# A change to a kernel

A Trainium2 kernel in raw Bass for eight cores. Each change is traced through the code before it is run; then its result is given, and at the end why.

## The inputs

From the reference program:

~~~python
kernel_name = 'mk_sandwich_d1_jaxref_2048_3e9a0f'
def setup_inputs(seed: int = 0):
    np.random.seed(seed)
    _w = jnp.asarray
    def _L0_attn_setup():
        import jax, jax.numpy as jnp
        import numpy as np
        B, T, D_MODEL = (4, 2048, 2048)
        NUM_HEADS, HEAD_SIZE = (16, 128)
        MODEL_SIZE = 2048
        key = jax.random.key(seed)
        ks = jax.random.split(key, 9)
        s = 0.02 / np.sqrt(D_MODEL)
        so = 0.02 / np.sqrt(NUM_HEADS * HEAD_SIZE)
        return {'query': jax.random.normal(ks[0], (B, T, D_MODEL), jnp.float32), 'w_q': jax.random.normal(ks[1], (D_MODEL, NUM_HEADS * HEAD_SIZE), jnp.float32) * s, 'b_q': jnp.zeros((NUM_HEADS * HEAD_SIZE,), jnp.float32), 'w_k': jax.random.normal(ks[2], (D_MODEL, NUM_HEADS * HEAD_SIZE), jnp.float32) * s, 'b_k': jnp.zeros((NUM_HEADS * HEAD_SIZE,), jnp.float32), 'w_v': jax.random.normal(ks[3], (D_MODEL, NUM_HEADS * HEAD_SIZE), jnp.float32) * s, 'b_v': jnp.zeros((NUM_HEADS * HEAD_SIZE,), jnp.float32), 'w_o': jax.random.normal(ks[4], (NUM_HEADS * HEAD_SIZE, MODEL_SIZE), jnp.float32) * so, 'b_o': jnp.zeros((MODEL_SIZE,), jnp.float32)}
    _L0_attn_in = _L0_attn_setup()
    def _L0_ffn_setup():
        import jax, jax.numpy as jnp
        import numpy as np
        ZERO_POINT = 128.0
        def _dequant(wq, scale):
            return (wq.astype(jnp.float32) - ZERO_POINT) * scale[:, None]
        key = jax.random.key(seed)
        ks = jax.random.split(key, 7)
        H, I = (2048, 8192)
        B, S = (2, 2048)
        hidden_state = jax.random.normal(ks[0], (B, S, H), dtype=jnp.float32)
        gate_w = jax.random.randint(ks[1], (I, H), 0, 256, dtype=jnp.int32)
        up_w = jax.random.randint(ks[2], (I, H), 0, 256, dtype=jnp.int32)
        down_w = jax.random.randint(ks[3], (H, I), 0, 256, dtype=jnp.int32)
        gate_scale = jax.random.uniform(ks[4], (I,), dtype=jnp.float32) * 0.02
        up_scale = jax.random.uniform(ks[5], (I,), dtype=jnp.float32) * 0.02
        down_scale = jax.random.uniform(ks[6], (H,), dtype=jnp.float32) * 0.02
        return {'hidden_state': hidden_state, 'gate_w': gate_w, 'gate_scale': gate_scale, 'up_w': up_w, 'up_scale': up_scale, 'down_w': down_w, 'down_scale': down_scale}
    _L0_ffn_in = _L0_ffn_setup()
    _d = {
        "L0_attn_query": _L0_attn_in["query"],
        "L0_attn_w_q": _L0_attn_in["w_q"],
        "L0_attn_b_q": _L0_attn_in["b_q"],
        "L0_attn_w_k": _L0_attn_in["w_k"],
        "L0_attn_b_k": _L0_attn_in["b_k"],
        "L0_attn_w_v": _L0_attn_in["w_v"],
        "L0_attn_b_v": _L0_attn_in["b_v"],
        "L0_attn_w_o": _L0_attn_in["w_o"],
        "L0_attn_b_o": _L0_attn_in["b_o"],
        "L0_ffn_gate_w": _L0_ffn_in["gate_w"],
        "L0_ffn_gate_scale": _L0_ffn_in["gate_scale"],
        "L0_ffn_up_w": _L0_ffn_in["up_w"],
        "L0_ffn_up_scale": _L0_ffn_in["up_scale"],
        "L0_ffn_down_w": _L0_ffn_in["down_w"],
        "L0_ffn_down_scale": _L0_ffn_in["down_scale"],
    }
    _x0 = _d["L0_attn_query"]
    _d["L0_attn_query"] = jax.random.normal(jax.random.fold_in(jax.random.key(seed), 1), (8, 4096, 2048), dtype=_x0.dtype)
    del _x0
    return _d
~~~

## The kernel

This version passes the check below. Parts that the changes do not touch are left out, as marked.

~~~python
import numpy as np
from contextlib import ExitStack
import concourse.bass as bass
import concourse.mybir as mybir
from concourse.bass_utils import run_bass_kernel_spmd
F32 = mybir.dt.float32
BF16 = mybir.dt.bfloat16
I32 = mybir.dt.int32
AF = mybir.ActivationFunctionType
ALU = mybir.AluOpType
AX = mybir.AxisListType
T = 4096
D = 2048
NH = 16
FF = 8192
NC = D // 128
NI = FF // 128
NG = T // 512
NT = T // 128
NS = NH * NG
EPS = 1e-5
QSCALE = float(1.0 / np.sqrt(128.0))
SHIFT = 35.0
NCONV = 384
NB = 8
LN_EXP = "natural_log_exp_and_others"
def units(s):
    return 2 * (s % NG) + 2 if 0 <= s < NS else 0
UBASE = [0]
# ... lines 30 to 108 stand in the diff
    bv_h = dram("bv", [128, NH], F32, "ExternalInput")
    bo_h = dram("bo", [D], F32, "ExternalInput")
    wgi_h = dram("wg", [NI, 128, NC, 128], I32, "ExternalInput")
    wui_h = dram("wu", [NI, 128, NC, 128], I32, "ExternalInput")
    wdi_h = dram("wd", [4, 16, 128, 4, 512], I32, "ExternalInput")
# ... lines 114 to 134 left out
    with ctx:
# ... lines 136 to 141 left out
        XT = region(131072)
        KV = region(20480)
        QB = region(3072)
        VB = region(2048)
        WB = region(16384)
        ST = region(12288)
        CV = region(4096)
# ... lines 149 to 153 left out
        OB = region(2048)
        SQ = region(2048)
        def sb(name, free, dt, at):
            return nc.alloc_sbuf_tensor_at(name, [128] + list(free), dt, offset=at)
        def small(name, n, dt=F32):
            size = n * (2 if dt == BF16 else 4)
            return sb(name, [n], dt, region((size + 31) // 32 * 32))
        xT = [sb(f"xT{g}", [NC, 512], BF16, XT + 16384 * g) for g in range(NG)]
        kb = [sb(f"k{i}", [512], BF16, KV + 1024 * i) for i in range(10)]
        vb = [sb(f"v{i}", [512], BF16, KV + 1024 * (19 - i)) for i in range(10)]
        qb = [sb(f"q{i}", [512], BF16, QB + 1024 * i) for i in range(3)]
# ... lines 165 to 170 left out
        hi_t = sb("lhi", [512], BF16, HL)
        lo_t = sb("llo", [512], BF16, HL + 1024)
        oraw = sb("oraw", [512], F32, OR)
        lr = sb("lr", [512], F32, LR)
# ... lines 175 to 181 stand in the diff
        og = [sb(f"og{i}", [NH, 512], BF16, XT + 65536 + 16384 * i) for i in range(2)]
        bo_t = sb("bo_t", [D], F32, XT + 98304)
        xr = [sb(f"xr{i}", [D], F32, XT + 98304 + 8192 * (1 + i)) for i in range(2)]
        osb = [sb("osb0", [D], F32, XT + 98304 + 24576), sb("osb1", [D], F32, KV)]
        x1t = [sb(f"x1t{i}", [D], F32, KV + 8192 * (1 + i)) for i in range(2)]
# ... lines 187 to 193 stand in the diff
        XB = [PB, KV + 32768]
        xb = [sb(f"xb{i}", [4, NC, 128], BF16, XB[i]) for i in range(2)]
        xs = [[sb(f"xs{i}{j}", [D], F32, XB[i] + 8192 * j) for j in range(2)]
# ... lines 197 to 204 left out
        ident = small("ident", 128, BF16)
        mask2 = small("mask2", 256, BF16)
        ones = small("ones", 128, BF16)
# ... lines 208 to 210 left out
        zero_t = small("zero_t", 1)
        bq_t = small("bq_t", NH)
        bk_t = small("bk_t", NH)
        bv_t = small("bv_t", NH)
# ... lines 215 to 221 stand in the diff
        mv = [sc[:, 2 * n:2 * n + 2] for n in range(4)]
# ... lines 223 to 229 stand in the diff
        ps_r = [E(nc.psum_tensor(f"ps_r{n}", [128, 512], F32)) for n in range(2)]
        bank = [ps_s[0][:, 0:512], ps_s[0][:, 512:1024],
                ps_s[1][:, 0:512], ps_s[1][:, 512:1024],
                ps_o[:], ps_m[:], ps_r[0][:], ps_r[1][:]]
        ps_mb = ps_m[:].bitcast(BF16)
        ps_rb = [ps_r[n][:].bitcast(BF16) for n in range(2)]
        def sem(name):
            return E(nc.semaphore(name))
        const = sem("const")
        io_rdy = sem("io_rdy")
        cst_ld = sem("cst_ld")
        pe_s, pe_pv, pe_it, pe_ms = sem("pe_s"), sem("pe_pv"), sem("pe_it"), sem("pe_ms")
        pe_w, pe_tr = sem("pe_w"), sem("pe_tr")
        pe_g, pe_u, pe_d = sem("pe_g"), sem("pe_u"), sem("pe_d")
        ac_exp, ac_ev, ac_or, ac_vt = sem("ac_exp"), sem("ac_ev"), sem("ac_or"), sem("ac_vt")
        ac_sl, ac_sq, ac_ln, ac_lr = sem("ac_sl"), sem("ac_sq"), sem("ac_ln"), sem("ac_lr")
        ac_rl, ac_rs, ac_xn, ac_cv = sem("ac_rl"), sem("ac_rs"), sem("ac_xn"), sem("ac_cv")
# ... lines 247 to 259 stand in the diff
        o_st = [sem(f"o_st{n}") for n in range(2)]
        wo_ld = sem("wo_ld")
        og_ld = [sem(f"og_ld{n}") for n in range(2)]
        bo_ld = sem("bo_ld")
        xr_ld = [sem(f"xr_ld{n}") for n in range(2)]
        x1_st = [sem(f"x1_st{n}") for n in range(2)]
        x2_st = [sem(f"x2_st{n}") for n in range(2)]
        wgu_ld = [sem(f"wgu_ld{n}") for n in range(6)]
        wd_ld = [sem(f"wd_ld{n}") for n in range(8)]
        ds_ld = sem("ds_ld")
        xb_ld = [sem(f"xb_ld{n}") for n in range(2)]
        xs_ld = [sem(f"xs_ld{n}") for n in range(4)]
        out_st = [sem(f"out_st{n}") for n in range(4)]
        block = E(nc.Block())
# ... lines 274 to 280 stand in the diff
            return 2 * ((b + tt // 2) % 2) + tt % 2
        XS_USE = {}
        for b_ in range(NB):
# ... lines 284 to 289 left out
        def _(t):
            def score(u, s, n):
                g = s % NG
# ... lines 293 to 299 stand in the diff
                def key(kt):
                    return kb[(k0 + kt // 4) % 10][:, kt % 4 * 128:kt % 4 * 128 + 128]
                if n < 2 * g:
                    for j in range(2):
                        ins = t.matmul(dst[:, 512 * j:512 * j + 512], lhsT=key(2 * n + j),
                                       rhs=q[:], start=True, stop=True)
                elif n == 2 * g:
# ... lines 307 to 310 left out
                    ins = t.matmul(dst[:, 640:1024], lhsT=key(4 * g + 1),
                                   rhs=q[:, 128:512], start=True, stop=True)
                else:
                    ins = t.matmul(dst[:, 0:256], lhsT=key(4 * g + 2), rhs=q[:, 256:512],
                                   start=True, stop=True)
                ins.then_inc(pe_s, 1)
            def pv(u, s, n):
                g = s % NG
                k0 = s - g
                if n < 2 * g:
                    t.wait_ge(ac_exp, u + 1)
# ... lines 322 to 330 left out
                if n < 2 * g:
                    for j in range(2):
                        ins = t.matmul(ps_o[:], lhsT=val(2 * n + j),
                                       rhs=p[:, 512 * j:512 * j + 512],
                                       start=(n == 0 and j == 0), stop=False)
                elif n == 2 * g:
# ... lines 337 to 340 left out
                    ins = t.matmul(ps_o[:, 128:512], lhsT=val(4 * g + 1),
                                   rhs=p[:, 640:1024], start=False, stop=False)
                else:
# ... lines 344 to 400 stand in the diff
                    ins.then_inc(pe_ms, 1)
                elif kind == "L":
                    misc_free(f)
                    t.wait_ge(dv_hl, f[1] + 1)
                    t.matmul(ps_m[:], lhsT=ones[:], rhs=hi_t[:], start=True, stop=False)
# ... lines 406 to 420 stand in the diff
                for n, sl in enumerate(SLOTS[s]):
                    attn = 0 <= s < NS
                    if attn:
                        u = UBASE[s] + n
# ... lines 425 to 462 left out
            for b in range(NB):
# ... lines 464 to 487 left out
                for c in range(4):
                    bk4 = bset(b + c + 1)
                    for icq in range(16):
                        di = (4 * b + c) * 16 + icq
                        t.wait_ge(wd_ld[di % 8], 16 * (di // 8 + 1))
                        for kk in range(4):
# ... lines 494 to 496 left out
                            for tt in range(4):
                                if ic == 0:
# ... lines 499 to 504 left out
                                    else:
                                        t.wait_ge(ac_tr, 2 * NT)
                                ins = t.matmul(bk4[tt],
# ... lines 508 to 510 left out
                        ins.then_inc(pe_d, 1)
        @block.scalar
        def _(a):
            def rstd(n, c, seen):
                a.wait_ge(dv_ag, seen)
                a.activation(out=rs_c[c], in_=mv[c][:, 1:2], func=AF.Ln, bias=eps_t[:],
                             scale=1.0).then_inc(ac_rl, 1)
                a.wait_ge(ac_rl, n)
                a.activation(out=rs_c[c], in_=rs_c[c], func=AF.Exp, bias=zero_t[:],
                             scale=-0.5).then_inc(ac_rs, 1)
            def ln_rstd(i):
                if i >= 2:
                    a.wait_ge(ac_xn, i - 1)
                rstd(i + 1, i % 2, i + 1)
# ... lines 525 to 534 stand in the diff
                a.wait_ge(pe_s, u + 1)
                if u >= 3:
                    a.wait_ge(pe_pv, u - 2)
                    a.wait_ge(dv_l, u - 2)
                if n == 0:
# ... lines 540 to 546 stand in the diff
                    a.wait_ge(dv_ob, s)
                a.copy(out=oraw[:], in_=ps_o[:]).then_inc(ac_or, 1)
            def filler(f):
                kind = f[0]
# ... lines 551 to 566 stand in the diff
                        j = ITEM[f[:2]]
                        a.wait_ge(pe_it, j + 1)
# ... lines 569 to 575 stand in the diff
                        elif kind == "K":
                            a.activation(out=kb[p % 10][:], in_=src, func=AF.Identity,
                                         bias=bk_t[:, h:h + 1], scale=1.0
                                         ).then_inc(ac_ev, 1)
                        else:
                            a.activation(out=vT[p % 2][:], in_=src, func=AF.Identity,
                                         bias=bv_t[:, h:h + 1], scale=1.0
                                         ).then_inc(ac_ev, 1)
                elif kind == "VT":
# ... lines 585 to 590 stand in the diff
                    a.wait_ge(ac_sl, q + 1)
                    a.activation(out=bb_c, in_=bb_c, func=AF.Exp, bias=zero_t[:],
                                 scale=0.5).then_inc(ac_sq, 1)
                elif kind == "L":
                    s = f[1]
                    a.wait_ge(pe_ms, MISC[f] + 1)
                    a.activation(out=lr[:], in_=ps_m[:], func=AF.Ln, bias=zero_t[:],
                                 scale=1.0).then_inc(ac_ln, 1)
                    a.wait_ge(ac_ln, s + 1)
                    a.activation(out=lr[:], in_=lr[:], func=AF.Exp, bias=zero_t[:],
                                 scale=-1.0).then_inc(ac_lr, 1)
                elif kind == "CV" and f[1] % 2 == 0:
# ... lines 603 to 606 left out
                    a.activation(out=cvt[0][:], in_=stg[k % 3][:], func=AF.Copy,
                                 bias=-128.0, scale=1.0).then_inc(ac_cv, 1)
# ... lines 609 to 673 left out
            for b in range(NB):
                bk4 = bset(b)
                for ic in range(NI):
# ... lines 677 to 680 left out
                    a.activation(out=sg[ic % 2][:], in_=bk4[2 * (ic % 2)], func=AF.Silu,
                                 bias=zero_t[:], scale=gs_t[:, ic:ic + 1]
# ... lines 683 to 690 left out
            block_rstd(NB - 1)
            for tt in range(4):
                block_norm(NB - 1, tt)
# ... lines 694 to 705 stand in the diff
            def nmr(n, c):
                v.wait_ge(ac_rs, n)
                v.scalar_tensor_tensor(out=nm_c[c], in0=mv[c][:, 0:1], scalar=-1.0,
                                       in1=rs_c[c], op0=ALU.mult, op1=ALU.mult
                                       ).then_inc(dv_nm, 1)
            def row_sum(u, s, n):
# ... lines 712 to 715 left out
                if n < 2 * g:
                    v.wait_ge(ac_exp, u + 1)
# ... lines 718 to 723 left out
                elif n == 2 * g:
# ... lines 725 to 738 left out
                    v.tensor_tensor(out=acc[:, 896:1024], in0=acc[:, 896:1024],
                                    in1=p[:, 512:640], op=ALU.add).then_inc(dv_l, 1)
                else:
                    v.wait_ge(dv_mk, 2 * s + 2)
                    v.wait_ge(dv_l, u)
                    v.tensor_tensor(out=acc[:, 256:512], in0=acc[:, 256:512],
                                    in1=p[:, 0:256], op=ALU.add).then_inc(dv_l, 1)
            def row_fold(s):
                v.wait_ge(dv_l, UBASE[s + 1])
                v.tensor_tensor(out=acc[:, 0:512], in0=acc[:, 0:512],
                                in1=acc[:, 512:1024], op=ALU.add).then_inc(dv_t, 1)
                v.wait_ge(dv_t, 3 * s + 2)
                if s >= 1:
                    v.wait_ge(pe_ms, MISC[("L", s - 1)] + 1)
# ... lines 753 to 756 left out
            def mask(u, s, n):
                p = pb[u % 3]
                v.wait_ge(ac_exp, u + 1)
                if n == 2 * (s % NG):
                    v.tensor_tensor(out=p[:, 512:768], in0=p[:, 512:768], in1=mask2[:],
                                    op=ALU.mult)
                v.tensor_tensor(out=p[:, 0:128], in0=p[:, 0:128], in1=mask2[:, 0:128],
# ... lines 764 to 770 stand in the diff
                v.wait_ge(ac_or, s + 1)
                if s >= 2:
# ... lines 773 to 779 stand in the diff
                    if half == 0:
# ... lines 781 to 838 stand in the diff
                    v.wait_ge(c_ld[k % 3], 16 * (k // 3 + 1))
                    if k >= 3:
                        v.wait_ge(c_st[1], 16 * (k // 2))
# ... lines 842 to 852 left out
            v.tensor_scalar(out=bq_t[:], in0=bq_t[:], scalar1=QSCALE, scalar2=None,
                            op0=ALU.mult, op1=ALU.bypass).then_inc(const, 1)
            ln_stats(0)
            nmr(1, 0)
            for s in STEPS:
                for n, sl in enumerate(SLOTS[s]):
                    if 0 <= s < NS:
                        u = UBASE[s] + n
                        row_sum(u, s, n)
                        if n + 1 < units(s):
                            if n + 1 >= 2 * (s % NG):
                                mask(u + 1, s, n + 1)
                        else:
                            if s + 1 < NS and (s + 1) % NG == 0:
# ... lines 867 to 873 stand in the diff
                w = 4 * i + n
                v.wait_ge(pe_w, w + 1)
                if n == 0 and i >= 1:
                    v.wait_ge(dv_ag, NT + 2 * i - 1)
# ... lines 878 to 880 left out
                v.tensor_tensor(out=part, in0=bank[n], in1=bo_t[:, 512 * n:512 * n + 512],
                                op=ALU.add).then_inc(dv_w, 1)
                v.wait_ge(dv_w, w + 1)
                ins = v.bn_stats(out=stats[2][:, 6 * n:6 * n + 6], in_=part)
                if n == 3:
                    ins.then_inc(dv_st, 1)
                    v.wait_ge(dv_st, NT + 2 * i + 1)
                    if i >= 1:
                        v.wait_ge(dv_nm, NT + 2 * i - 1)
# ... lines 890 to 953 left out
            for b in range(NB):
                bk4 = bset(b)
                for ic in range(NI):
# ... lines 957 to 959 left out
                    v.scalar_tensor_tensor(out=hT[:, ic, :], in0=bk4[2 * (ic % 2) + 1],
                                           scalar=us_t[:, ic:ic + 1], in1=sg[ic % 2][:],
                                           op0=ALU.mult, op1=ALU.mult).then_inc(dv_h, 1)
# ... lines 963 to 967 left out
                if b == 0:
                    v.wait_ge(ds_ld, 16)
                    for n in range(2):
                        v.wait_ge(x1_st[n], 16 * (NT // 2))
# ... lines 972 to 978 left out
        def _(g):
            def w_load(wi):
                g.dma_start(out=wb[wi % 4][:], in_=w_h[wi % 3][wi // 3]
# ... lines 982 to 1022 stand in the diff
            def xb_load(b):
                for n in range(2):
                    g.wait_ge(x2_st[n], 16 * (2 * b + 2))
# ... lines 1026 to 1028 left out
            def xs_load(b, tt):
                sl = xs_slot(b, tt)
                g.dma_start(out=xs[sl // 2][sl % 2][:], in_=x1_h[4 * b + tt]
                            ).then_inc(xs_ld[sl], 16)
            def out_store(b, tt):
                sl = xs_slot(b, tt)
                i = 4 * b + tt
                g.wait_ge(dv_xa, i + 1)
                g.dma_start(out=out_h[128 * i:128 * i + 128, :], in_=xs[sl // 2][sl % 2][:]
                            ).then_inc(out_st[sl], 16)
# ... lines 1039 to 1041 left out
            for n in range(2):
                g.wait_ge(c_st[n], 16 * (NCONV // 2))
            for n in range(2):
                g.wait_ge(x2_st[n], 16 * (NT // 2))
# ... lines 1046 to 1075 left out
        def _(q):
            for dst, src in ((bq_t, bq_h), (bk_t, bk_h), (bv_t, bv_h), (gs_t, gs_h),
                             (us_t, us_h)):
# ... lines 1079 to 1088 stand in the diff
                else:
                    q.wait_ge(dv_cv, k // 2 + 1)
            def c_load(k):
# ... lines 1092 to 1099 left out
            q.wait_ge(ac_xn, NT)
# ... lines 1101 to 1107 left out
            def xr_load(i):
                if i < 2:
                    q.wait_ge(pe_it, ITEM[("V", NS - 2 + i)] + 1)
# ... lines 1111 to 1121 left out
            def wgu_load(gi):
                k, m = gi // 2, gi % 2
                if gi >= 6:
                    q.wait_ge(pe_g if m == 0 else pe_u, k - 2)
                q.dma_start(out=wgu[gi % 6][:], in_=(wg_h if m == 0 else wu_h)[k % NI]
                            ).then_inc(wgu_ld[gi % 6], 16)
# ... lines 1128 to 1134 left out
            for i in range(NT):
                x1_store(i)
                if i + 2 < NT:
                    xr_load(i + 2)
                if i >= 2:
                    x2_store(i - 2)
# ... lines 1141 to 1151 stand in the diff
            for di in range(8):
                wd_load(di)
            for b in range(NB):
                for j in range(2 * NI):
                    gi = 2 * NI * b + j + 6
                    if gi < 2 * NI * NB:
                        wgu_load(gi)
                for j in range(64):
                    di = 64 * b + j + 8
                    if di < 64 * NB:
                        wd_load(di)
    return nc
def _prep_inputs(
# ... lines 1165 to 1202 left out
~~~

## The check

Each version is built for the chip and then run in the instruction-level simulator with its race detector on. The run must end, and the outputs must be finite and agree with the reference within bounds. A version can fail by a data race, a semaphore race, a deadlock, NaN or inf, wrong values, a read of memory that it has not written, or a refusal by the build. The simulator fills memory that was never written with NaN and refuses most reads of bytes that still belong to an earlier tile.

## Change 1, to the kernel above

~~~diff
--- before.py
+++ after.py
@@ -30,79 +30,99 @@
 for _s in range(NS):
     UBASE.append(UBASE[-1] + units(_s))
 NU = UBASE[NS]
-def conv_items(s):
-    lo, hi = 6, 127
-    if s < lo or s > hi:
-        return range(0)
-    n = hi - lo + 1
-    return range((s - lo) * NCONV // n, (s - lo + 1) * NCONV // n)
-def fillers(s):
-    p = s + 2
+PACE = [(0, 2.3), (5, 3.32), (11, 4.35), (19, 5.35), (72, 10.3)]
+PACE_END = [(0, 2.3), (5, 3.32), (11, 4.35), (19, 5.35), (54, 8.3), (72, 8.4)]
+def begun(h, t):
+    pace = PACE_END if h == NH - 1 else PACE
+    for (t0, f0), (t1, f1) in zip(pace, pace[1:]):
+        if t <= t1:
+            return NG * h + f0 + (f1 - f0) * (t - t0) / (t1 - t0)
+def filler_block(p):
     out = []
-    if 0 <= p < NG:
+    if p == 0:
         for i in range(4):
-            out += [("TR", 4 * p + i, 0), ("TR", 4 * p + i, 1)]
-    if p < NS:
-        for dc in range(NC):
-            if dc == 8 and s + 1 >= 0:
-                out.append(("VT", s + 1))
-            out.append(("Q", p, dc))
-        for dc in range(NC):
-            if dc == 4 and s - 1 >= 0:
-                out.append(("L", s - 1))
-            if dc == 10:
-                out.append(("NQ", p))
-            out.append(("K", p, dc))
-        for dc in range(NC):
-            if dc == 10:
-                out.append(("NK", p))
-            out.append(("V", p, dc))
-    else:
-        if s + 1 < NS:
-            out.append(("VT", s + 1))
-        out.append(("L", s - 1))
+            out += [("TR", i, 0), ("TR", i, 1)]
+    kqv = [(k, p, dc) for k in "KQV" for dc in range(NC)] if p < NS else [("", p, 0)]
+    for n, f in enumerate(kqv):
+        if p >= 1:
+            if n == 0:
+                out.append(("RQ", p - 1))
+            if n == 4 or p == NS:
+                out.append(("SR", p - 1))
+            if n == 6 or p == NS:
+                out.append(("VT", p - 1))
+            if n == 10 or p == NS:
+                out.append(("MH", p - 1))
+        if n == 20:
+            out.append(("SK", p))
+        if n == 28:
+            out.append(("NK", p))
+        if n == 32:
+            out.append(("RK", p))
+        if n == 36:
+            out.append(("SQ", p))
+        if n == 44:
+            out.append(("NQ", p))
+        if p < NS:
+            out.append(f)
+        if p < NG - 1 and n % 6 == 2:
+            i = 4 * (p + 1) + n // 12
+            out.append(("TR", i, n // 6 % 2))
     return out
-def slots(s):
-    n = max(units(s), 1)
-    out = [[] for _ in range(n)]
-    fl = fillers(s)
-    for k, f in enumerate(fl):
-        out[k * n // len(fl)].append(f)
-    cv = list(conv_items(s))
-    for k, c in enumerate(cv):
-        out[(2 * k + 1) * n // (2 * len(cv))].append(("CV", c))
+def deal():
+    line = []
+    for p in range(NS + 1):
+        blk = filler_block(p)
+        line += [(p + 0.25 * k / len(blk) if p == NS else p + k / len(blk), f)
+                 for k, f in enumerate(blk)]
+    out = {-1: [[]]}
+    at = 0
+    while line[at][0] < begun(0, 0):
+        out[-1][0].append(line[at][1])
+        at += 1
+    cv = 0
+    for s in range(NS):
+        h, g = s // NG, s % NG
+        n_slots = units(s)
+        out[s] = []
+        for n in range(n_slots):
+            sl = []
+            if n == 1 and s >= 1:
+                sl.append(("L", s - 1))
+            goal = begun(h, g * g + g + n + 1)
+            while at < len(line) and line[at][0] < goal:
+                sl.append(line[at][1])
+                at += 1
+            if n == min(2, n_slots - 1) and s >= 1:
+                sl.append(("OB", s - 1))
+            u = UBASE[s] + n
+            while cv < NCONV and u >= 46 and cv * 1092 < (u - 46) * NCONV:
+                sl.append(("CV", cv))
+                cv += 1
+            out[s].append(sl)
+    out[NS] = [[("L", NS - 1), ("OB", NS - 1)]]
     return out
-STEPS = list(range(-2, NS + 1))
-SLOTS = {s: slots(s) for s in STEPS}
+SLOTS = deal()
+STEPS = list(range(-1, NS + 1))
+IN_ORDER = [f for s in STEPS for sl in SLOTS[s] for f in sl]
 ITEM = {}
-EV_ACT = {}
-EV_DVE = {}
-for _s in STEPS:
-    for _sl in SLOTS[_s]:
-        for _f in _sl:
-            if _f[0] == "TR":
-                ITEM[_f] = len(ITEM)
-                if _f[2] == 0:
-                    EV_ACT[_f] = len(EV_ACT) + 1
-                else:
-                    EV_DVE[_f] = len(EV_DVE) + 1
-            elif _f[0] in "QKV" and _f[-1] == NC - 1:
-                ITEM[_f[:2]] = len(ITEM)
-                EV_ACT[_f[:2]] = len(EV_ACT) + 1
-ITEM_AT = {j: f for f, j in ITEM.items()}
+for _f in IN_ORDER:
+    if _f[0] in "KQV" and _f[-1] == NC - 1:
+        ITEM[_f[:2]] = len(ITEM)
 MISC = {}
-for _s in STEPS:
-    for _sl in SLOTS[_s]:
-        for _f in _sl:
-            if _f[0] in ("VT", "L", "NQ", "NK"):
-                MISC[_f] = len(MISC)
+for _f in IN_ORDER:
+    if _f[0] in ("VT", "L", "NQ", "NK", "TR"):
+        MISC[_f] = len(MISC)
 MISC_AT = {j: f for f, j in MISC.items()}
+XBUF = [i % 3 if i < 27 else (i - 27) % 2 for i in range(NT)]
+XUSE = [XBUF[:i].count(XBUF[i]) for i in range(NT)]
+XPREV = [max([j for j in range(i) if XBUF[j] == XBUF[i]], default=None) for i in range(NT)]
 def build():
     nc = bass.Bass("TRN2", target_bir_lowering=False)
     def dram(name, shape, dt, kind):
         return nc.dram_tensor(name, shape, dt, kind=kind).ap()
     x_h = dram("x", [T, D], F32, "ExternalInput")
-    w_h = [dram(n, [NH, 128, NC, 128], F32, "ExternalInput") for n in ("wq", "wk", "wv")]
+    w_h = [dram(n, [NH, 128, NC, 128], F32, "ExternalInput") for n in ("wk", "wq", "wv")]
     wo_h = dram("wo", [NH, 128, D], F32, "ExternalInput")
     bq_h = dram("bq", [128, NH], F32, "ExternalInput")
     bk_h = dram("bk", [128, NH], F32, "ExternalInput")
@@ -175,7 +195,8 @@
         ob = [sb(f"ob{i}", [512], BF16, OB + 1024 * i) for i in range(2)]
         sqq = sb("sqq", [512], BF16, SQ)
         sqk = sb("sqk", [512], BF16, SQ + 1024)
-        xin = [sb(f"xin{i}", [D], F32, ST + 8192 * i) for i in range(2)]
+        xin = [sb(f"xin{i}", [D], F32, at) for i, at in
+               enumerate((ST, ST + 8192, XT + 16384 * 7 + 8192))]
         xn_a = [sb(f"xn{i}", [D], BF16, XT + 16384 * 7 + 4096 * i) for i in range(2)]
         xn_b = sb("xnb", [D], BF16, KV + 8 * 1024)
         wo_t = sb("wo_t", [NH, D], BF16, XT)
@@ -187,7 +208,9 @@
         xn2 = [sb(f"xn2{i}", [D], BF16, KV + 24576 + 4096 * i) for i in range(2)]
         x2t = [sb(f"x2t{i}", [D], BF16, KV + 32768 + 4096 * i) for i in range(2)]
         hT = sb("hT", [NI, 512], BF16, XT)
-        wgu = [sb(f"wgu{i}", [NC, 128], BF16, XT + 65536 + 4096 * i) for i in range(6)]
+        wgu = [sb(f"wgu{i}", [NC, 128], BF16,
+                  XT + 65536 + 4096 * i if i < 4 else KV + 50176 + 4096 * (i - 4))
+               for i in range(6)]
         ds_t = sb("ds_t", [D], F32, XT + 90112)
         wdp = [sb(f"wdp{i}", [4, 512], BF16, XT + 98304 + 4096 * i) for i in range(8)]
         dsb = [sb(f"dsb{i}", [D], F32, KV + 8192 * i) for i in range(4)]
@@ -215,7 +238,7 @@
         gs_t = small("gs_t", NI)
         us_t = small("us_t", NI)
         st_t = small("st", 96)
-        sc = small("sc", 24)
+        sc = small("sc", 25)
         def cell(n):
             return sc[:, n:n + 1]
         stats = [st_t[:, 24 * n:24 * n + 24] for n in range(4)]
@@ -223,7 +246,7 @@
         rs_c = [cell(8 + n) for n in range(4)]
         nm_c = [cell(12 + n) for n in range(4)]
         nq_c, nk_c, km_c, pr_c, bb_c = [cell(16 + n) for n in range(5)]
-        mh_c = [cell(21), cell(22)]
+        mh_c = [cell(21 + n) for n in range(4)]
         ps_s = [E(nc.psum_tensor(f"ps_s{n}", [128, 1024], F32)) for n in range(2)]
         ps_o = E(nc.psum_tensor("ps_o", [128, 512], F32))
         ps_m = E(nc.psum_tensor("ps_m", [128, 512], F32))
@@ -247,13 +270,14 @@
         ac_on, ac_x2, ac_tr = sem("ac_on"), sem("ac_x2"), sem("ac_tr")
         ac_sg, ac_r4, ac_ap = sem("ac_sg"), sem("ac_r4"), sem("ac_ap")
         dv_st, dv_ag, dv_nm, dv_ev = sem("dv_st"), sem("dv_ag"), sem("dv_nm"), sem("dv_ev")
+        ac_tx = sem("ac_tx")
         dv_l, dv_t, dv_mk, dv_hl = sem("dv_l"), sem("dv_t"), sem("dv_mk"), sem("dv_hl")
         dv_sq, dv_nq, dv_nk, dv_km = sem("dv_sq"), sem("dv_nq"), sem("dv_nk"), sem("dv_km")
         dv_pr, dv_mh, dv_ob, dv_cv = sem("dv_pr"), sem("dv_mh"), sem("dv_ob"), sem("dv_cv")
         dv_w, dv_x1 = sem("dv_w"), sem("dv_x1")
         dv_h, dv_d, dv_a4, dv_n4, dv_xa = (sem("dv_h"), sem("dv_d"), sem("dv_a4"),
                                            sem("dv_n4"), sem("dv_xa"))
-        x_ld = [sem(f"x_ld{n}") for n in range(2)]
+        x_ld = [sem(f"x_ld{n}") for n in range(3)]
         w_ld = [sem(f"w_ld{n}") for n in range(4)]
         c_ld = [sem(f"c_ld{n}") for n in range(3)]
         c_st = [sem(f"c_st{n}") for n in range(2)]
@@ -274,7 +298,7 @@
         def xn_of(t):
             return xn_a[t % 2] if t < 28 else xn_b
         def wi_of(kind, p):
-            return 3 * (p // NG) + "QKV".index(kind)
+            return 3 * (p // NG) + "KQV".index(kind)
         def xs_slot(b, tt):
             if b < NB - 1:
                 return 2 * (b % 2) + tt % 2
@@ -293,7 +317,7 @@
                 if u >= 2:
                     t.wait_ge(ac_exp, u - 1)
                 if n == 0:
-                    t.wait_ge(ac_ev, EV_ACT[("K", s)])
+                    t.wait_ge(ac_ev, ITEM[("Q", s)] + 1)
                 dst = ps_s[u % 2]
                 q = qb[s % 3]
                 k0 = s - g
@@ -344,57 +368,55 @@
                     ins = t.matmul(ps_o[:, 256:512], lhsT=val(4 * g + 2), rhs=p[:, 0:256],
                                    start=False, stop=True)
                 ins.then_inc(pe_pv, 1)
-            def ring_free(j):
-                if j >= 2:
-                    f = ITEM_AT[j - 2]
-                    if f in EV_ACT:
-                        t.wait_ge(ac_ev, EV_ACT[f])
-                    else:
-                        t.wait_ge(dv_ev, EV_DVE[f])
             def misc_free(f):
                 if MISC[f] == 0:
                     return
-                kind, e = MISC_AT[MISC[f] - 1]
+                was = MISC_AT[MISC[f] - 1]
+                kind, e = was[:2]
                 if kind == "VT":
                     t.wait_ge(ac_vt, e + 1)
                 elif kind == "L":
                     t.wait_ge(ac_ln, e + 1)
                 elif kind == "NQ":
                     t.wait_ge(dv_nq, e + 1)
+                elif kind == "NK":
+                    t.wait_ge(dv_nk, e + 1)
+                elif was[2] == 0:
+                    t.wait_ge(ac_tx, e + 1)
                 else:
-                    t.wait_ge(dv_nk, e + 1)
+                    t.wait_ge(dv_ev, e + 1)
             def filler(f):
                 kind = f[0]
-                if kind == "TR":
-                    _, i, half = f
-                    j = ITEM[f]
-                    t.wait_ge(ac_xn, i + 1)
-                    ring_free(j)
-                    for c in range(8):
-                        lo = (8 * half + c) * 128
-                        ins = t.transpose(ps_rb[j % 2][:, 128 * c:128 * c + 128],
-                                          xn_of(i)[:, lo:lo + 128], ident[:])
-                    ins.then_inc(pe_it, 1)
-                elif kind in "QKV":
+                if kind in "KQV":
                     _, p, dc = f
                     j = ITEM[f[:2]]
                     wi = wi_of(kind, p)
                     if dc == 0:
-                        ring_free(j)
+                        if j >= 2:
+                            t.wait_ge(ac_ev, j - 1)
                         if p % NG == 0:
                             t.wait_ge(w_ld[wi % 4], 16 * (wi // 4 + 1))
-                        if p < NG and kind == "Q":
-                            t.wait_ge(ac_ev, EV_ACT[("TR", 4 * p + 3, 0)])
-                            t.wait_ge(dv_ev, EV_DVE[("TR", 4 * p + 3, 1)])
+                        if p < NG and kind == "K":
+                            t.wait_ge(ac_tx, 4 * p + 4)
+                            t.wait_ge(dv_ev, 4 * p + 4)
                     ins = t.matmul(ps_r[j % 2][:], lhsT=wb[wi % 4][:, dc, :],
                                    rhs=xT[p % NG][:, dc, :],
                                    start=(dc == 0), stop=(dc == NC - 1))
                     if dc == NC - 1:
                         ins.then_inc(pe_it, 1)
+                elif kind == "TR":
+                    _, i, half = f
+                    t.wait_ge(ac_xn, i + 1)
+                    misc_free(f)
+                    for c in range(8):
+                        lo = (8 * half + c) * 128
+                        ins = t.transpose(ps_mb[:, 128 * c:128 * c + 128],
+                                          xn_of(i)[:, lo:lo + 128], ident[:])
+                    ins.then_inc(pe_ms, 1)
                 elif kind == "VT":
                     q = f[1]
                     misc_free(f)
-                    t.wait_ge(ac_ev, EV_ACT[("V", q)])
+                    t.wait_ge(ac_ev, ITEM[("V", q)] + 1)
                     for c in range(4):
                         ins = t.transpose(ps_mb[:, 128 * c:128 * c + 128],
                                           vT[q % 2][:, 128 * c:128 * c + 128], ident[:])
@@ -406,15 +428,15 @@
                     ins = t.matmul(ps_m[:], lhsT=ones[:], rhs=lo_t[:],
                                    start=False, stop=True)
                     ins.then_inc(pe_ms, 1)
+                elif kind == "NK":
+                    misc_free(f)
+                    t.wait_ge(dv_sq, 2 * f[1] + 1)
+                    ins = t.matmul(ps_m[:], lhsT=ones[:], rhs=sqk[:], start=True, stop=True)
+                    ins.then_inc(pe_ms, 1)
                 elif kind == "NQ":
                     misc_free(f)
-                    t.wait_ge(dv_sq, 2 * f[1] + 1)
+                    t.wait_ge(dv_sq, 2 * f[1] + 2)
                     ins = t.matmul(ps_m[:], lhsT=ones[:], rhs=sqq[:], start=True, stop=True)
-                    ins.then_inc(pe_ms, 1)
-                elif kind == "NK":
-                    misc_free(f)
-                    t.wait_ge(dv_sq, 2 * f[1] + 2)
-                    ins = t.matmul(ps_m[:], lhsT=ones[:], rhs=sqk[:], start=True, stop=True)
                     ins.then_inc(pe_ms, 1)
             t.wait_ge(const, 1)
             for s in STEPS:
@@ -525,10 +547,10 @@
             def ln_apply(i):
                 a.wait_ge(dv_nm, i + 1)
                 if 2 <= i < 28:
-                    a.wait_ge(pe_it, ITEM[("TR", i - 2, 1)] + 1)
+                    a.wait_ge(pe_ms, MISC[("TR", i - 2, 1)] + 1)
                 elif i > 28:
-                    a.wait_ge(pe_it, ITEM[("TR", i - 1, 1)] + 1)
-                a.activation(out=xn_of(i)[:], in_=xin[i % 2][:], func=AF.Identity,
+                    a.wait_ge(pe_ms, MISC[("TR", i - 1, 1)] + 1)
+                a.activation(out=xn_of(i)[:], in_=xin[XBUF[i]][:], func=AF.Identity,
                              bias=nm_c[i % 2], scale=rs_c[i % 2]).then_inc(ac_xn, 1)
             def exp(u, s, n):
                 g = s % NG
@@ -540,7 +562,7 @@
                     a.wait_ge(dv_mh, s + 1)
                 w = 256 if n == 2 * g + 1 else 1024
                 a.activation(out=pb[u % 3][:, 0:w], in_=ps_s[u % 2][:, 0:w], func=AF.Exp,
-                             bias=mh_c[s % 2], scale=1.0).then_inc(ac_exp, 1)
+                             bias=mh_c[s % 4], scale=1.0).then_inc(ac_exp, 1)
             def oraw_out(s):
                 a.wait_ge(pe_pv, UBASE[s + 1])
                 if s >= 1:
@@ -551,16 +573,15 @@
                 if kind == "TR":
                     _, i, half = f
                     if half == 0:
-                        j = ITEM[f]
                         p, lo = i // 4, i % 4 * 128
-                        a.wait_ge(pe_it, j + 1)
+                        a.wait_ge(pe_ms, MISC[f] + 1)
                         a.copy(out=xT[p][:, 0:8, lo:lo + 128],
-                               in_=ps_rb[j % 2].rearrange("p (c t) -> p c t", t=128)
-                               ).then_inc(ac_ev, 1)
+                               in_=ps_mb.rearrange("p (c t) -> p c t", t=128)
+                               ).then_inc(ac_tx, 1)
                     elif i + 1 < NT:
                         ln_rstd(i + 1)
                         ln_apply(i + 1)
-                elif kind in "QKV":
+                elif kind in "KQV":
                     if f[2] == NC - 1:
                         p = f[1]
                         h = p // NG
@@ -569,7 +590,7 @@
                         src = ps_r[j % 2][:]
                         if kind == "Q":
                             if p >= 3:
-                                a.wait_ge(dv_sq, 2 * (p - 3) + 1)
+                                a.wait_ge(dv_sq, 2 * (p - 3) + 2)
                             a.activation(out=qb[p % 3][:], in_=src, func=AF.Identity,
                                          bias=bq_t[:, h:h + 1], scale=QSCALE
                                          ).then_inc(ac_ev, 1)
@@ -585,6 +606,8 @@
                     q = f[1]
                     a.wait_ge(pe_ms, MISC[f] + 1)
                     a.copy(out=vb[q % 10][:], in_=ps_mb[:, 0:512]).then_inc(ac_vt, 1)
+                elif kind == "SR":
+                    q = f[1]
                     a.wait_ge(dv_pr, q + 1)
                     a.activation(out=bb_c, in_=pr_c, func=AF.Ln, bias=zero_t[:],
                                  scale=1.0).then_inc(ac_sl, 1)
@@ -694,12 +717,12 @@
         @block.vector
         def _(v):
             def ln_stats(i):
-                v.wait_ge(x_ld[i % 2], 16 * (i // 2 + 1))
+                v.wait_ge(x_ld[XBUF[i]], 16 * (XUSE[i] + 1))
                 if i >= 2:
                     v.wait_ge(dv_nm, i - 1)
                 for c in range(4):
                     ins = v.bn_stats(out=stats[i % 2][:, 6 * c:6 * c + 6],
-                                     in_=xin[i % 2][:, 512 * c:512 * c + 512])
+                                     in_=xin[XBUF[i]][:, 512 * c:512 * c + 512])
                 ins.then_inc(dv_st, 1)
                 v.wait_ge(dv_st, i + 1)
                 v.bn_aggr(out=mv[i % 2], in_=stats[i % 2]).then_inc(dv_ag, 1)
@@ -764,7 +787,7 @@
                                 op=ALU.mult).then_inc(dv_mk, 1)
             def bound(q):
                 v.wait_ge(ac_sq, q + 1)
-                v.tensor_scalar(out=mh_c[q % 2], in0=bb_c, scalar1=-1.01, scalar2=SHIFT,
+                v.tensor_scalar(out=mh_c[q % 4], in0=bb_c, scalar1=-1.01, scalar2=SHIFT,
                                 op0=ALU.mult, op1=ALU.add).then_inc(dv_mh, 1)
             def o_out(s):
                 v.wait_ge(ac_lr, s + 1)
@@ -773,7 +796,7 @@
                     v.wait_ge(o_st[s % 2], 16 * (s // 2))
                 v.tensor_tensor(out=ob[s % 2][:], in0=oraw[:], in1=lr[:], op=ALU.mult
                                 ).then_inc(dv_ob, 1)
-            def filler(f, s):
+            def filler(f):
                 kind = f[0]
                 if kind == "TR":
                     _, i, half = f
@@ -781,58 +804,54 @@
                         if i + 1 < NT:
                             ln_stats(i + 1)
                     else:
-                        j = ITEM[f]
                         p, lo = i // 4, i % 4 * 128
-                        v.wait_ge(pe_it, j + 1)
+                        v.wait_ge(pe_ms, MISC[f] + 1)
                         v.tensor_copy(out=xT[p][:, 8:16, lo:lo + 128],
-                                      in_=ps_rb[j % 2].rearrange("p (c t) -> p c t", t=128)
+                                      in_=ps_mb.rearrange("p (c t) -> p c t", t=128)
                                       ).then_inc(dv_ev, 1)
                         if i + 1 < NT:
                             nmr(i + 2, (i + 1) % 2)
-                elif kind == "K":
-                    _, p, dc = f
-                    if dc == 0 and p >= 1:
-                        bound(p - 1)
-                    elif dc == 4:
-                        v.wait_ge(ac_ev, EV_ACT[("Q", p)])
-                        if p >= 1:
-                            v.wait_ge(pe_ms, MISC[("NQ", p - 1)] + 1)
-                        v.tensor_tensor(out=sqq[:], in0=qb[p % 3][:], in1=qb[p % 3][:],
-                                        op=ALU.mult).then_inc(dv_sq, 1)
-                    elif dc == 12 and s >= 1:
-                        o_out(s - 1)
-                elif kind == "V":
-                    _, p, dc = f
-                    if dc == 0:
-                        v.wait_ge(pe_ms, MISC[("NQ", p)] + 1)
-                        if p >= 1:
-                            v.wait_ge(dv_pr, p)
-                        v.tensor_reduce(out=nq_c, in_=ps_m[:], axis=AX.X, op=ALU.max
-                                        ).then_inc(dv_nq, 1)
-                    elif dc == 4:
-                        v.wait_ge(ac_ev, EV_ACT[("K", p)])
-                        if p >= 1:
-                            v.wait_ge(pe_ms, MISC[("NK", p - 1)] + 1)
-                        v.tensor_tensor(out=sqk[:], in0=kb[p % 10][:], in1=kb[p % 10][:],
-                                        op=ALU.mult).then_inc(dv_sq, 1)
-                    elif dc == NC - 1:
-                        v.wait_ge(pe_ms, MISC[("NK", p)] + 1)
-                        v.tensor_reduce(out=nk_c, in_=ps_m[:], axis=AX.X, op=ALU.max
-                                        ).then_inc(dv_nk, 1)
-                        v.wait_ge(dv_nk, p + 1)
-                        if p % NG == 0:
-                            v.tensor_copy(out=km_c, in_=nk_c).then_inc(dv_km, 1)
-                        else:
-                            v.tensor_tensor(out=km_c, in0=km_c, in1=nk_c, op=ALU.max
-                                            ).then_inc(dv_km, 1)
-                        v.wait_ge(dv_km, p + 1)
-                        if p >= 1:
-                            v.wait_ge(ac_sl, p)
-                        v.tensor_scalar(out=pr_c, in0=nq_c, scalar1=km_c, scalar2=1e-18,
-                                        op0=ALU.mult, op1=ALU.max).then_inc(dv_pr, 1)
-                elif kind == "VT" and s + 2 >= NS:
+                elif kind == "SK":
+                    p = f[1]
+                    v.wait_ge(ac_ev, ITEM[("K", p)] + 1)
+                    if p >= 1:
+                        v.wait_ge(pe_ms, MISC[("NK", p - 1)] + 1)
+                    v.tensor_tensor(out=sqk[:], in0=kb[p % 10][:], in1=kb[p % 10][:],
+                                    op=ALU.mult).then_inc(dv_sq, 1)
+                elif kind == "SQ":
+                    p = f[1]
+                    v.wait_ge(ac_ev, ITEM[("Q", p)] + 1)
+                    if p >= 1:
+                        v.wait_ge(pe_ms, MISC[("NQ", p - 1)] + 1)
+                    v.tensor_tensor(out=sqq[:], in0=qb[p % 3][:], in1=qb[p % 3][:],
+                                    op=ALU.mult).then_inc(dv_sq, 1)
+                elif kind == "RK":
+                    p = f[1]
+                    v.wait_ge(pe_ms, MISC[("NK", p)] + 1)
+                    if p >= 1:
+                        v.wait_ge(dv_pr, p)
+                    v.tensor_reduce(out=nk_c, in_=ps_m[:], axis=AX.X, op=ALU.max
+                                    ).then_inc(dv_nk, 1)
+                    v.wait_ge(dv_nk, p + 1)
+                    if p % NG == 0:
+                        v.tensor_copy(out=km_c, in_=nk_c).then_inc(dv_km, 1)
+                    else:
+                        v.tensor_tensor(out=km_c, in0=km_c, in1=nk_c, op=ALU.max
+                                        ).then_inc(dv_km, 1)
+                elif kind == "RQ":
+                    p = f[1]
+                    v.wait_ge(pe_ms, MISC[("NQ", p)] + 1)
+                    v.tensor_reduce(out=nq_c, in_=ps_m[:], axis=AX.X, op=ALU.max
+                                    ).then_inc(dv_nq, 1)
+                    v.wait_ge(dv_nq, p + 1)
+                    v.wait_ge(dv_km, p + 1)
+                    if p >= 1:
+                        v.wait_ge(ac_sl, p)
+                    v.tensor_scalar(out=pr_c, in0=nq_c, scalar1=km_c, scalar2=1e-18,
+                                    op0=ALU.mult, op1=ALU.max).then_inc(dv_pr, 1)
+                elif kind == "MH":
                     bound(f[1])
-                elif kind == "L" and s + 2 >= NS:
+                elif kind == "OB":
                     o_out(f[1])
                 elif kind == "CV" and f[1] % 2 == 1:
                     k = f[1]
@@ -867,7 +886,7 @@
                                 mask(u + 1, s + 1, 0)
                             row_fold(s)
                     for f in sl:
-                        filler(f, s)
+                        filler(f)
                 if s == -1:
                     mask(0, 0, 0)
             def o_evac(i, n):
@@ -982,41 +1001,49 @@
                             ).then_inc(w_ld[wi % 4], 16)
             def og_load(gi):
                 s = NS - NG + gi
+                if gi < 2:
+                    g.wait_ge(pe_it, ITEM[("V", NS - 4 + gi)] + 1)
                 g.wait_ge(o_st[s % 2], 16 * (s // 2 + 1))
                 g.dma_start(out=og[gi % 2][:],
                             in_=o_h.rearrange("h p t -> p h t")[:, :, 512 * gi:512 * gi + 512]
                             ).then_inc(og_ld[gi % 2], 16)
+            def dead_group(p):
+                j = p - (NS - NG)
+                if j != 4 and j != 5 and j != 7:
+                    g.wait_ge(pe_it, ITEM[("V", p)] + 1)
+                if j < 4:
+                    g.dma_start(out=wo_t[:, 4 * j:4 * j + 4, :],
+                                in_=wo_h.rearrange("h p n -> p h n")[:, 4 * j:4 * j + 4, :]
+                                ).then_inc(wo_ld, 16)
+                elif j == 6:
+                    g.dma_start(out=bo_t[:], in_=bo_h.partition_broadcast(128)
+                                ).then_inc(bo_ld, 16)
             g.iota(ioj[:], pattern=[[1, 128]], base=0, channel_multiplier=0)
             g.iota(ioi[:], pattern=[[0, 128]], base=0, channel_multiplier=1
                    ).then_inc(io_rdy, 1)
             for wi in range(4):
+                if wi >= 1:
+                    g.wait_ge(ac_xn, (0, 2, 4, 8)[wi])
                 w_load(wi)
             for s in STEPS:
-                p = s + 2
                 for sl in SLOTS[s]:
                     for f in sl:
-                        if f[0] in "QKV" and f[2] == NC - 1 and p % NG == NG - 1:
-                            wi = wi_of(f[0], p) + 4
+                        if f[0] in "KQV" and f[2] == NC - 1 and f[1] % NG == NG - 1:
+                            wi = wi_of(f[0], f[1]) + 4
                             if wi < 3 * NH:
                                 g.wait_ge(pe_it, ITEM[f[:2]] + 1)
                                 w_load(wi)
-                        if f[0] == "L":
+                        if f[0] == "V" and f[2] == NC - 1 and f[1] >= NS - NG:
+                            dead_group(f[1])
+                        if f[0] == "OB":
                             e = f[1]
                             g.wait_ge(dv_ob, e + 1)
                             g.dma_start(out=o_h[e // NG][:, e % NG * 512:e % NG * 512 + 512],
                                         in_=ob[e % 2][:]).then_inc(o_st[e % 2], 16)
-                if NS - NG <= p < NS:
-                    j = p - (NS - NG)
-                    g.wait_ge(pe_it, ITEM[("V", p)] + 1)
-                    if j < 4:
-                        g.dma_start(out=wo_t[:, 4 * j:4 * j + 4, :],
-                                    in_=wo_h.rearrange("h p n -> p h n")[:, 4 * j:4 * j + 4, :]
-                                    ).then_inc(wo_ld, 16)
-                    elif j < 6:
-                        og_load(j - 4)
-                    elif j == 6:
-                        g.dma_start(out=bo_t[:], in_=bo_h.partition_broadcast(128)
-                                    ).then_inc(bo_ld, 16)
+                if s == NS - NG + 1:
+                    og_load(0)
+                elif s == NS - NG + 2:
+                    og_load(1)
             for gi in range(2, NG):
                 g.wait_ge(pe_w, 16 * (gi - 1))
                 og_load(gi)
@@ -1079,10 +1106,10 @@
                 q.dma_start(out=dst[:], in_=src).then_inc(cst_ld, 16)
             q.wait_ge(const, 1)
             for i in range(NT):
-                if i >= 2:
-                    q.wait_ge(ac_xn, i - 1)
-                q.dma_start(out=xin[i % 2][:], in_=x_h[128 * i:128 * i + 128, :]
-                            ).then_inc(x_ld[i % 2], 16)
+                if XPREV[i] is not None:
+                    q.wait_ge(ac_xn, XPREV[i] + 1)
+                q.dma_start(out=xin[XBUF[i]][:], in_=x_h[128 * i:128 * i + 128, :]
+                            ).then_inc(x_ld[XBUF[i]], 16)
             def converted(k):
                 if k % 2 == 0:
                     q.wait_ge(ac_cv, k // 2 + 1)
@@ -1141,11 +1168,10 @@
                 if i == 28:
                     for n in range(2):
                         q.wait_ge(c_st[n], 16 * (NCONV // 2))
-                    for gi in range(4):
+                    q.wait_ge(pe_w, 112)
+                    for gi in range(6):
                         wgu_load(gi)
             q.wait_ge(pe_w, 4 * NT)
-            for gi in range(4, 6):
-                wgu_load(gi)
             q.dma_start(out=ds_t[:], in_=ds_h.partition_broadcast(128)).then_inc(ds_ld, 16)
             x2_store(30)
             x2_store(31)
~~~

### Trace

1. The hunks, in order.
- Scheduling: `filler_block`, `deal`, `PACE` replace `fillers`/`slots`. `TR` becomes a `MISC` user, `ITEM` counts only K, Q, V, and `XBUF`/`XUSE`/`XPREV` are new.
- `w_h` order becomes K, Q, V.
- `xin` gets a third buffer at `XT + 16384 * 7 + 8192`.
- `wgu` 4 and 5 move to `KV + 50176`.
- `sc` grows to 25 cells and `mh_c` to four; semaphore `ac_tx` is new and `x_ld` has three.
- PE: `score` waits on Q's item; `ring_free` goes; transposes go to `ps_mb`; `misc_free` gains TR cases; NK comes before NQ.
- ACT: TR evacuates from `ps_mb` and increments `ac_tx`; `SR` is split from VT; exp's bias is `mh_c[s % 4]`.
- DVE: SK, SQ, RK, RQ, MH and OB become fillers.
- GpSimd: weight loads are paced, `dead_group` is added, `og_load` is moved.
- Sync queue: x loads use `XPREV`, and six `wgu` loads sit at i = 28.

2. Small cells: `mh_c` uses cells 21 to 24 of 25, and nq to bb use 16 to 20. There is no overlap. `small` rounds 100 bytes up to 128, from 96 before; this closes.

3. Third `xin`: it covers the second half of xT[7], with `xn_a` in the first half. `XBUF` sends i = 26 to buffer 2 as its last use. Then 27 goes to 0, 28 to 1, 29 to 0, 30 to 1 and 31 to 0. For i = 27, `XUSE` is 9 (uses 0, 3, ..., 24) and `XPREV` is 24, so the load waits `ac_xn` 25. Could TR(28, 1) overwrite token 26 while it is read? The DVE copy waits `pe_ms` for a transpose that waits `ac_xn` 29, which lies after token 26's apply. This closes.

4. Conversion order: stg shares the ST bytes with `xin`, and the sync queue passes `q.wait_ge(ac_xn, NT)` before the later loads. If a CV came before TR(31) in ACT's order, it would hang. The first CV needs (u-46)*384 > 0, so u = 47. At u = 46 (g = 6, n = 4, t = 47) the goal is 5.35 + 4.95*28/53 = 7.97, so block 6, which holds TR 28 to 31, is already dealt. This closes. The last CV needs u - 46 above 383*1092/384 = 1089.2, so u = 1136 of 1152, and all 384 are dealt.

5. `wgu` 4 and 5: KV + 20480 + 3072 + 2048 + 16384 puts ST at KV + 41984, so KV + 50176 is ST + 8192 and the pair ends at the end of CV. The loads wait for all `c_st`. `wgu` 0 to 3 lie on og[0], whose last reader is gi = 6 (i = 24 to 27), and `q.wait_ge(pe_w, 112)` covers it. Definitions in left-out lines that might share those bytes cannot be checked.

6. `og_load(0)` after step 121 waits V(124). The end pace reaches 5.0 at t = 16.2, so V(124) falls in step 123. GpSimd is blocked meanwhile. OB(122) in step 123 needs store 120, issued in step 121, so no cycle forms. og[0] is xT[4], dead after V(124). This closes.

7. Now the shared bank `ps_m`. Every VT, L, NQ, NK and TR goes through `misc_free`, which waits for the previous `MISC` user's consumer. The question is whether each consumer comes in its engine's order before anything that waits on the next user. Block 0 begins with TR(0,0) to TR(3,1). For TR(0,1), PE waits `ac_tx` 1, which ACT's copy of TR(0,0) gives; for TR(1,0) it waits `dv_ev` 1. These alternate without trouble.

8. Within block 0, `if p < NG - 1 and n % 6 == 2` inserts a TR after the matmul at n = 2, 8, 14, 20, 26, 32, 38 and 44. NK(0) is appended at n = 28 and RK(0) at n = 32 ahead of that trip's TR. So the user after NK finds its consumer RK already earlier in DVE's order. This closes for NK.

9. NQ(0): `if n == 44: out.append(("NQ", p))`, then the matmul ("V", 0, 12), then the TR test. 44 = 6*7 + 2, so TR is inserted in the same trip: i = 4*1 + 44//12 = 7, half = 44//6 % 2 = 7 % 2 = 1. `MISC` therefore has NQ(0) directly followed by TR(7, 1). No L can fall between, because step -1 deals everything up to 2.3 before step 0.

10. Who frees the bank? For TR(7, 1), PE runs `misc_free`, with `was` = ("NQ", 0), so `t.wait_ge(dv_nq, e + 1)` means `dv_nq` at 1. The printed increment of `dv_nq` is in RQ: `v.tensor_reduce(out=nq_c, in_=ps_m[:], ...).then_inc(dv_nq, 1)`. RQ(0) is appended by `if n == 0: out.append(("RQ", p - 1))` in block 1, after all of block 0.

11. Does DVE reach RQ(0) first? DVE walks the same slot list, and step -1 has one slot with both. It meets ("TR", 7, 1) before RQ(0). With half = 1 it runs `v.wait_ge(pe_ms, MISC[f] + 1)`. `MISC[f]` is the index of TR(7, 1), so this needs PE's increment after those eight transposes. PE has issued none of them, since it sits in `misc_free`. One increment per `MISC` user means no other increment supplies the count.

12. Cycle: PE waits for `dv_nq` 1 before transposing TR(7, 1); DVE waits for that transpose before its RQ(0), which alone gives `dv_nq` 1. Could ACT break it? ACT's half-1 branch only normalises token 8 and increments neither `dv_nq` nor `pe_ms`. The Trainium skill's overview says that each engine has its own instruction stream and that engines synchronize only through semaphores, so neither waiting stream can skip ahead.

13. Could an earlier fault come first? Before this point run TR 0 to 7, K(0), Q(0) and part of V(0). Weight loads wait `ac_xn` 2 and 4 for wi 1 and 2; ACT reaches these in the first TRs, ahead of Q(0). SK(0) at n = 20 follows K(0)'s end at n = 15, and SQ(0) at n = 36 follows Q(0)'s end at n = 31. K(0) waits `ac_tx` 4 and `dv_ev` 4, both given by block 0's first TRs. No earlier fault appears in printed lines.

14. Ranking: the circular wait of steps 9 to 12 is certain on every schedule and arises in the opening step, before any attention unit. The `wgu` overlap question is later and unproven. The forecast is a hang: PE at TR(7, 1) and DVE at the same filler wait on each other.

Verdict before the run: it deadlocks (chance of passing: 3 in 100).

### Result

The version deadlocked.

~~~text
DeadlockException: Deadlock detected!
simulate(): machine quiescent with 5 timeline(s) still parked — deadlock:
  Core 0: DVE waits for PE, PE waits for DVE.
  Core 0: DVE is stuck at I-57408 (EventSemaphore, just before kernel.py:809): pe_ms (Sem106) is 17 and must be >= 18. PE I-383 (Matmult, kernel.py:413) would add 1, but comes 8 instructions after I-375, where PE is stuck; 558 more instructions would add to it.
  Core 0: PE is stuck at I-375 (EventSemaphore, just before kernel.py:413): dv_nq (Sem140) is 0 and must be >= 1. DVE I-57413 (TensorReduce, kernel.py:844) would add 1, but comes 5 instructions after I-57408, where DVE is stuck; 127 more instructions would add to it.
  Core 0: ACT is stuck at I-46910 (EventSemaphore, just before kernel.py:553): dv_nm (Sem132) is 8 and must be >= 9. DVE I-57411 (TensorScalarPtr, kernel.py:731) would add 1, but comes 3 instructions after I-57408, where DVE is stuck; 87 more instructions would add to it.
  Core 0: SP is stuck at I-70609 (EventSemaphore, just before kernel.py:1111): ac_xn (Sem122) is 8 and must be >= 9. ACT I-46912 (Activation, kernel.py:553) would add 1, but comes 2 instructions after I-46910, where ACT is stuck; 23 more instructions would add to it.
  Core 0: PL is stuck at I-70038 (EventSemaphore, just before kernel.py:1041): dv_ob (Sem145) is 0 and must be >= 1. DVE I-57604 (TensorTensor, kernel.py:797) would add 1, but comes 196 instructions after I-57408, where DVE is stuck; 127 more instructions would add to it.
~~~

## Trying a fix

Steps 9 to 12 found this. PE at line 413 waits for `dv_nq` 1 in `misc_free` before TR(7, 1). DVE at line 809 has `pe_ms` 17, needs 18 for that filler, and its line 844, RQ(0), comes later. A repair must place `NQ` behind its block's last TR.

~~~diff
--- before.py
+++ after.py
@@ -62,5 +62,5 @@
         if n == 36:
             out.append(("SQ", p))
-        if n == 44:
+        if n == 45:
             out.append(("NQ", p))
         if p < NS:
~~~

The last TR of a block is inserted at n = 44, so NQ at 45 is followed within its block by no bank user, in blocks 0 to 6 alike. RQ opens the next block, ahead of its TR at n = 2. An L would have to start between fractions 0.93 and 1.0 to fall between them; the paces give none there. L does fall between NK and RK at some steps, but RK is dealt in the same slot. Left-out orders and races hidden by the early hang remain the risk. Chance of passing: 72 in 100.

The patched version passed the check.

The run confirms the cure in the simulator; the patched version was not run on a chip. Moving `NQ` one matmul later gives up nothing of the change. "A repair must place `NQ` behind its block's last TR" is too strong: an `RQ` filler placed between `NQ` and that TR would also break the cycle. An L between NK and RK still relies on the pace dealing RK before DVE waits for that L.

## Why change 1 failed

The rule comes from the code: a bank's consumer must precede, on its own engine, every wait of that engine that depends on the bank's next user, directly or through another engine. Before the change the transposes used the `ps_r` ring, and no VT or L was listed between `NQ` or `NK` and its reduce, so the late readers did no harm. The same waits are in the failing program, so a chip would hang too: the Trainium skill's guide to debugging hangs lists unsatisfiable semaphore waits as a cause.

The trace in hindsight. The forecast was right, and steps 9 to 12 decided it. The message's ACT wait for `dv_nm` 9 fits token 8 in step 12.

One detail is off: `ln_apply(31)`, which gives the 32nd `ac_xn`, runs in ACT's filler for TR(30, 1), so step 4's hang would need a CV ahead of that filler and not merely ahead of TR(31). Step 4's conclusion stands, because all of block 6 is dealt first.

Step 5 left open the `wgu` bytes in left-out definitions; the patched version keeps that placement and passed, so in the simulator that doubt closes. Step 8 covers a TR after NK in block 0 only. An L also falls between NK and RK: at step 3 the pace has reached 4.60, past NK(4) and short of RK(4), when L(2) is placed. The patched version ran that order and passed, since RK(4) follows in the same slot.

To carry over. When several users share one PSUM bank and a generated order places them on every engine, check that each user's reader comes, in the reading engine's list, before any wait there that depends on the next user, directly or through another engine, including at block ends where the reader is deferred to the next block.
